# A change to a kernel

A Trainium2 kernel in raw Bass. Each change is traced through the code before it is run; then its result is given, and at the end why.

## The inputs

From the reference program:

~~~python
kernel_name = 'mk_perceiver_d2_seqx_r4_64f019'
~~~

The reference program's inputs, by name, type and shape:

~~~text
x: float32 [16, 64, 256]
ctx_1024: float32 [16, 256, 256]
mask_BxS2_ik0: int32 [16, 256]
L0_xattn_ln_l_w: float32 [256]
L0_xattn_ln_l_b: float32 [256]
L0_xattn_ln_c_w: float32 [256]
L0_xattn_ln_c_b: float32 [256]
L0_xattn_Wq: float32 [256, 1024]
L0_xattn_Wkv: float32 [256, 2048]
L0_xattn_Wo: float32 [1024, 256]
L0_xattn_bo: float32 [256]
L0_attn_wq: float32 [256, 64]
L0_attn_bq: float32 [64]
L0_attn_wqc: float32 [64, 128]
L0_attn_bqc: float32 [128]
L0_attn_wqr: float32 [256, 128]
L0_attn_bqr: float32 [128]
L0_attn_wkv: float32 [256, 64]
L0_attn_bkv: float32 [64]
L0_attn_wkr: float32 [256, 128]
L0_attn_bkr: float32 [128]
L0_attn_wkc: float32 [64, 128]
L0_attn_bkc: float32 [128]
L0_attn_wv: float32 [64, 256]
L0_attn_bv: float32 [256]
L0_attn_wo: float32 [256, 256]
L0_attn_bo: float32 [256]
L0_ffn_ln1_g: float32 [256]
L0_ffn_ln1_b: float32 [256]
L0_ffn_ln2_g: float32 [256]
L0_ffn_ln2_b: float32 [256]
L0_ffn_Wq: float32 [256, 256]
L0_ffn_Wk: float32 [256, 256]
L0_ffn_Wv: float32 [256, 256]
L0_ffn_Wo: float32 [256, 256]
L0_ffn_Wg: float32 [256, 8]
L0_ffn_W1: float32 [8, 256, 1024]
L0_ffn_b1: float32 [8, 1024]
L0_ffn_W2: float32 [8, 1024, 256]
L0_ffn_b2: float32 [8, 256]
L1_xattn_Wq: float32 [256, 256]
L1_xattn_bq: float32 [256]
L1_xattn_Wk: float32 [256, 256]
L1_xattn_bk: float32 [256]
L1_xattn_Wv: float32 [256, 256]
L1_xattn_bv: float32 [256]
L1_xattn_Wo: float32 [256, 256]
L1_xattn_bo: float32 [256]
L1_attn_W_Q: float32 [256, 256]
L1_attn_W_K: float32 [256, 256]
L1_attn_W_V: float32 [256, 256]
L1_attn_W_O: float32 [256, 256]
L1_ffn_k0: bool [512, 1024]
L1_ffn_k1: bool [1024, 1024]
L1_ffn_k2: bool [1024, 256]
L1_ffn_s0: float32 []
L1_ffn_s1: float32 []
L1_ffn_s2: float32 []
~~~

## The kernel

This version passes the check below. Parts that the changes do not touch are left out, as marked.

~~~python
from contextlib import ExitStack
import numpy as np
import concourse.bass as bass
from concourse import mybir
F32 = mybir.dt.float32
F32R = mybir.dt.float32r
BF16 = mybir.dt.bfloat16
U8 = mybir.dt.uint8
U32 = mybir.dt.uint32
I32 = mybir.dt.int32
ALU = mybir.AluOpType
ACT = mybir.ActivationFunctionType
AX_X = mybir.AxisListType.X
P = 128
B, N, D, S = 16, 64, 256, 256
T = B * N // P
KD = D // P
H = 16
INNER = 1024
VW = 66
XVW = 18
E, F = 8, 1024
FT = F // P
# ... lines 24 to 32 left out
COLS = {}
# ... lines 34 to 38 left out
def build(nc, a, out):
    with ExitStack() as ctx:
        at = [(nc.sbuf_base + 31) // 32 * 32]
        def sb(name, shape, dt=F32):
            size = int(np.prod(shape[1:])) * (1 if dt == U8 else 2 if dt == BF16 else 4)
            here = at[0]
            at[0] += (size + 31) // 32 * 32
            assert at[0] <= nc.sbuf_usable_end, (name, at[0])
            return nc.alloc_sbuf_tensor_at(name, shape, dt, offset=here)
        def sem(name):
            return ctx.enter_context(nc.semaphore(name))
        ps = ctx.enter_context(nc.psum_tensor("ps", [P, 8, 512], F32))
# ... lines 51 to 54 left out
        ident = cst[:, C_IDENT:C_IDENT + P]
        identb = sb("identb", [P, P], BF16)
        causalb = sb("causalb", [P, N], BF16)
# ... lines 58 to 65 stand in the diff
        maskT = sb("maskT", [P, B, 2])
        maskTi = sb("maskTi", [P, B, 2], I32)
        padneg = sb("padneg", [P, B, S], BF16)
        head_of = cst[:, C_HEAD:C_HEAD + 8]
        par_of = cst[:, C_PAR:C_PAR + 2]
# ... lines 71 to 89 left out
        def vec(name, i=0):
            at0, _ = COLS[name]
            return col[:, at0 + i:at0 + i + 1]
        gw = sb("gw", [P, T, 4])
        tri = nc.alloc_sbuf_tensor_at("tri", [P, P], BF16, offset=at[0])
# ... lines 95 to 119 left out
        before = sb("before", [P, P], BF16)
# ... lines 121 to 124 left out
        class X0:
# ... lines 126 to 128 left out
            latT = sb("x0latT", [P, KD, P])
# ... lines 130 to 136 left out
            pT = sb("x0pT", [P, 8, 512])
# ... lines 138 to 140 left out
            attT = sb("x0attT", [P, 8, P])
# ... lines 142 to 148 left out
        at[0] = mark
        h = sb("h", [P, D])
        h1_at = at[0]
        class SB:
            hT = sb("sa_hT", [P, KD, P])
            cqkvT = sb("cqkvT", [P, P])
            rope = sb("rope", [P, 4, P])
            qbd = [sb(f"sa_qbd{i}", [P, KD, 2, 2, N]) for i in range(3)]
# ... lines 157 to 164 stand in the diff
            attT = sb("sa_attT", [P, KD, P])
# ... lines 166 to 172 stand in the diff
        yg_at = mark1 + 4 * KD * F
        ew1 = [sb(f"ew{i}_1", [P, KD, F]) for i in range(NW)]
        ew2_at = at[0]
        ew2 = [sb(f"ew{i}_2", [P, FT, D]) for i in range(NW2)]
# ... lines 177 to 191 left out
        end_moe, at[0] = at[0], h1_at
# ... lines 193 to 197 left out
        at[0] = w_mla_at
# ... lines 199 to 201 left out
        at[0] = w_sq_at + 8 * D
# ... lines 203 to 205 left out
        at[0] = end_moe
        maskrow = nc.alloc_sbuf_tensor_at("maskrow", [P, B // 2, S], I32, offset=u_at)
        at[0] = mark1
# ... lines 209 to 228 left out
        at[0] = mark2
# ... lines 230 to 237 left out
        ld = {k: sem("ld_" + k) for k in ("x", "rest", "const", "x0q", "x0k", "x0v", "x0o", "mla", "sq0", "sq1", "xw", "pad", "wg", "b2", "zero")}
# ... lines 239 to 280 left out
        LEAD = 5
        ITEMS = [("mla", _t) for _t in range(LEAD)]
# ... lines 283 to 288 left out
        def is_mla(n):
            return 0 <= n < len(ITEMS) and ITEMS[n][0] == "mla"
        def mla_pair(n):
            return is_mla(n) and is_mla(n + 1)
        def is_ffn(n):
            return 0 <= n < len(ITEMS) and ITEMS[n][0] == "ffn"
        def routed(span, n):
            return span == 0 and n < 2 * T and is_ffn(n)
        ROWS = {(k, _t): n * T + _t for k, n in (("mla", 0), ("mlp", 5)) for _t in range(T)}
# ... lines 298 to 304 left out
        for _n in range(-2, 2 * T + 2):
# ... lines 306 to 333 left out
        def row_apply(dve, t, src, dsts, phase):
            idx, one = ROWS[phase, t], bass.ds(t, 1)
# ... lines 336 to 348 left out
            def bank(self, t, k):
                return self.banks[self.at[t, k] % len(self.banks)]
            def wait_emptied(self, eng, t, k):
                eng.wait_ge(*self.emptied[self.at[t, k]])
            def wait_filled(self, eng, t, k):
                eng.wait_ge(self.fill, self.at[t, k] + 1)
            def wait_free(self, pe, t, k):
                n = self.at[t, k] - len(self.banks)
                if n >= 0:
                    pe.wait_ge(*self.emptied[n])
        class SA:
            fill = sem("sa_fill")
            by_act = sem("sa_by_act")
            by_dve = sem("sa_by_dve")
            tri = sem("sa_tri")
            tables = sem("sa_tables")
            ready = sem("sa_ready")
            frame = sem("sa_frame")
            v_frame = sem("sa_v_frame")
            roped0 = sem("sa_roped0")
            roped = sem("sa_roped")
# ... lines 370 to 378 stand in the diff
            x_done = sem("sa_x_done")
        class C0:
            fill, by_act, by_dve = SA.fill, SA.by_act, SA.by_dve
            A_hi = sem("c0_A_hi")
            w_hi = sem("c0_w_hi")
            w_lo = sem("c0_w_lo")
# ... lines 385 to 388 left out
            exp = sem("c0_exp")
            clip = sem("c0_clip")
            pv = sem("c0_pv")
# ... lines 392 to 395 left out
        FILLS = [(("x0", 0), k) for k in ("cT0", "cT1", "K0", "K1", "lat", "K2", "K3", "q0", "q1", "A00", "A01", "A10", "A11", "v0", "v1", "A20", "A21", "A30", "A31")]
# ... lines 397 to 417 left out
        for _lo, _hi in SPANS:
            if _lo:
                FILLS += X1_FILLS
            for _n in range(_lo, _hi + (1 if _lo else 4)):
                def _at(m, *kinds):
                    return [(m, k) for k in kinds if _lo <= m < _hi]
                def _routed(m, k):
# ... lines 425 to 446 stand in the diff
        def bank_of(t, k):
            return RS.bank(("x0", t), k)
        def wait_emptied(eng, t, k):
            RS.wait_emptied(eng, ("x0", t), k)
        def wait_filled(eng, t, k):
            RS.wait_filled(eng, ("x0", t), k)
        def wait_bank(pe, t, k):
            RS.wait_free(pe, ("x0", t), k)
        S_BANK, PV_BANK = (4, 5), 6
# ... lines 456 to 558 left out
            def fill_T(t, pg):
                pe.wait_ge(C0.att, 2 * t + pg + 1)
                wait_bank(pe, t, f"T{pg}")
                dst = bank_of(t, f"T{pg}")
                for j in range(4):
                    last = nc.tensor.transpose(dst[:, j * P:j * P + P], g.att[:, 4 * pg + j, :], ident)
                last.then_inc(C0.fill, 1)
# ... lines 566 to 636 left out
            def q(t):
                wait_filled(act, t, "q0")
                nc.scalar.activation(g.qT[:, 0:4, :], bank_of(t, "q0"), ACT.Copy).then_inc(C0.by_act, 1)
# ... lines 640 to 648 left out
            def v(t, i):
                wait_filled(act, t, f"v{i}")
                nc.scalar.activation(g.v[:, i // 2, 0:8, 0:64], bank_of(t, f"v{i}").rearrange("p (h d) -> p h d", h=8), ACT.Copy).then_inc(C0.by_act, 1)
# ... lines 652 to 696 left out
        def self_tables(dve):
            nc.vector.tensor_copy(identb[:, :], ident).then_inc(setup, 1)
            nc.vector.tensor_copy(causalb[:, :], cst[:, C_CAUSAL:C_CAUSAL + N]).then_inc(setup, 1)
            nc.vector.tensor_reduce(row_is[:, :], ident.rearrange("p (r c) -> p c r", c=32)[:, 0:8, :], AX_X, ALU.add).then_inc(setup, 1)
# ... lines 701 to 704 left out
            for b in range(2):
                half = slice(64 * b, 64 * b + 64)
                nc.vector.memset(frame[half, (1 - b) * XVW:(1 - b) * XVW + XVW], 0.0)
                nc.vector.memset(frame[half, b * XVW:b * XVW + 16], 0.0)
                last = nc.vector.memset(frame[half, b * XVW + 16:b * XVW + XVW], 1.0)
# ... lines 710 to 722 stand in the diff
                xt = x[:, t, :]
# ... lines 724 to 740 left out
                nc.vector.tensor_scalar(g.cT[:, 1, :], bank_of(t, "cT1"), vec("ln_c_w", 1), vec("ln_c_b", 1), ALU.mult, ALU.add).then_inc(C0.by_dve, 1)
# ... lines 742 to 747 left out
            def q(t):
                wait_filled(dve, t, "q1")
                nc.vector.tensor_copy(g.qT[:, 4:8, :], bank_of(t, "q1")).then_inc(C0.by_dve, 1)
# ... lines 751 to 760 left out
            def v(t, i):
                wait_filled(dve, t, f"v{i}")
                nc.vector.tensor_copy(g.v[:, i // 2, 8:16, 0:64], bank_of(t, f"v{i}").rearrange("p (h d) -> p h d", h=8)).then_inc(C0.by_dve, 1)
# ... lines 764 to 773 left out
                nc.vector.tensor_copy(g.attT[:, 4:8, :], bank_of(t, "T1")).then_inc(C0.by_dve, 1)
# ... lines 775 to 868 left out
        class C1:
            fill, by_act, by_dve = SA.fill, SA.by_act, SA.by_dve
            w_hi = sem("c1_w_hi")
            w_lo = sem("c1_w_lo")
# ... lines 873 to 878 left out
            neg_hi = sem("c1_neg_hi")
            neg = sem("c1_neg")
            e_ps = sem("c1_e_ps")
            exp = sem("c1_exp")
# ... lines 883 to 885 left out
        class R1:
            def bank(t, k):
                return RS.bank(("x1", t), k)
            def wait_emptied(eng, t, k):
                RS.wait_emptied(eng, ("x1", t), k)
            def wait_filled(eng, t, k):
                RS.wait_filled(eng, ("x1", t), k)
            def wait_free(pe, t, k):
                RS.wait_free(pe, ("x1", t), k)
        Q1 = ps[:, 4:8, :]
        def pe_x1(pe):
            g = X1
            def fill_lat(t):
                pe.wait_ge(rn_done, ROW_BASE["x1"] + t + 1)
                R1.wait_free(pe, t, "lat")
                for i in range(KD):
                    last = nc.tensor.transpose(R1.bank(t, "lat")[:, i * P:i * P + P], h[:, i * P:i * P + P], ident)
                last.then_inc(C1.fill, 1)
            def fill_q(t):
                R1.wait_emptied(pe, t, "lat")
# ... lines 906 to 912 stand in the diff
                if i == 0:
                    if t == 0:
                        pe.wait_ge(C1.w_lo, 1)
# ... lines 916 to 922 left out
                last.then_inc(C1.fill, 1)
# ... lines 924 to 956 left out
            def fill_neg(t, b):
                pe.wait_ge(C1.neg, 2 * t + b + 1)
                R1.wait_free(pe, t, f"neg{b}")
                nc.tensor.transpose(R1.bank(t, f"neg{b}")[:, 0:N].bitcast(BF16), g.neg[b][:, :, :].rearrange("p r c -> p (r c)"), identb[:, :]).then_inc(C1.fill, 1)
            def exponents(t, b):
                R1.wait_emptied(pe, t, f"neg{b}")
                quad_free(t, b, True)
                for kt in range(2):
                    keys = slice(b * S + kt * P, b * S + kt * P + P)
                    for hf in range(2):
                        at0 = (2 * kt + hf) * P
# ... lines 968 to 975 left out
            def fill_pv(t, half):
# ... lines 977 to 983 left out
                for hd in range(8 * half, 8 * half + 8):
                    hf, r, par = hd // 8, hd // 2 % 4, hd % 2
                    for kt in range(2):
                        for b in range(2):
                            last = nc.tensor.matmul(R1.bank(t, "pv")[64 * b:64 * b + 64, hd * XVW:hd * XVW + XVW],
                                                    g.pT[:, b, kt, r, hf, par * N:par * N + N], g.v[t % 2][:, 2 * b + kt, hd, :],
                                                    start=(kt == 0), stop=(kt == 1), skip_group_check=True)
                if half == 1:
                    last.then_inc(C1.fill, 1)
            def fill_T(t):
                R1.wait_emptied(pe, t, "pv")
                R1.wait_free(pe, t, "T")
                for i in range(KD):
                    last = nc.tensor.transpose(R1.bank(t, "T")[:, i * P:i * P + P], g.att[:, i * P:i * P + P], ident)
                last.then_inc(C1.fill, 1)
            def fill_y(t):
# ... lines 1000 to 1006 stand in the diff
                fill_k(0, 1)
# ... lines 1008 to 1044 left out
            def k(t):
                R1.wait_filled(act, t, "k0")
                nc.scalar.activation(g.kT[t % 2][:, 0, :], R1.bank(t, "k0"), ACT.Identity, bias=vec("xbk", 0)).then_inc(C1.by_act, 1)
            def v(t):
                R1.wait_filled(act, t, "v0")
                nc.scalar.activation(g.v[t % 2][:, 0:2, :, 0:16], R1.bank(t, "v0").rearrange("p (k h d) -> p k h d", k=2, d=16), ACT.Copy).then_inc(C1.by_act, 1)
            def neg(t, b):
                R1.wait_filled(act, t, f"neg{b}")
                nc.scalar.activation(g.negT[b][:, :], R1.bank(t, f"neg{b}")[:, 0:N].bitcast(BF16), ACT.Copy).then_inc(C1.by_act, 1)
            def exps(t, b):
                act.wait_ge(C1.e_ps, 2 * t + b + 1)
                if t > 0:
                    R1.wait_filled(act, t - 1, "pv")
                for kt in range(2):
                    nc.scalar.activation(g.pT[:, b, kt, :, :, :].rearrange("p r f n -> p r (f n)"), Q1[:, :, kt * S:kt * S + S], ACT.Exp,
                                         bias=maskT[:, 2 * t + b, kt:kt + 1], scale=0.25).then_inc(C1.exp, 1)
# ... lines 1061 to 1107 left out
            def k(t):
                R1.wait_filled(dve, t, "k1")
                nc.vector.tensor_scalar(g.kT[t % 2][:, 1, :], R1.bank(t, "k1"), vec("xbk", 1), None, ALU.add).then_inc(C1.by_dve, 1)
            def v(t):
                R1.wait_filled(dve, t, "v1")
                nc.vector.tensor_copy(g.v[t % 2][:, 2:4, :, 0:16], R1.bank(t, "v1").rearrange("p (k h d) -> p k h d", k=2, d=16)).then_inc(C1.by_dve, 1)
# ... lines 1114 to 1196 left out
        def pe_self(pe, span, last):
# ... lines 1198 to 1205 left out
                    last = nc.tensor.transpose(RS.bank(n, "hT")[:, k * P:k * P + P], h[:, k * P:k * P + P], ident)
# ... lines 1207 to 1217 left out
                        last = nc.tensor.matmul(RS.bank(n, "rope")[:, i * P:i * P + P], w_mla[:, k, P + i * P:2 * P + i * P], g.hT[:, k, :],
                                                start=(k == 0), stop=(k == 1))
# ... lines 1220 to 1226 left out
            def fill_qk(n, what):
# ... lines 1228 to 1234 left out
                last.then_inc(SA.fill, 1)
            def fill_v(n):
# ... lines 1237 to 1239 left out
                else:
                    for k in range(KD):
                        last = nc.tensor.matmul(RS.bank(n, "v")[:, 0:D], g.hT[:, k, :], square(n)[:, k, 2, :], start=(k == 0), stop=(k == 1))
# ... lines 1243 to 1252 stand in the diff
                    pe.wait_ge(C0.exp, 8 * T)
                    pe.wait_ge(C0.att, 2 * T)
                if mla:
                    pe.wait_ge(SA.rope, ITEMS[n][1] + 1)
                else:
                    RS.wait_emptied(pe, n, "k")
                RS.wait_emptied(pe, n, "qkc" if mla else "q")
                causal = ITEMS[n][0] != "ffn"
                if causal:
                    for r in range(4):
                        nc.tensor.matmul(QS[:, r, 0:D], identb[:, :], causalb[:, :].rearrange("p (o n) -> p o n", o=1).broadcast_to((P, 4, N)),
# ... lines 1264 to 1301 stand in the diff
                for j in range(8):
                    r, par = divmod(j, 2)
                    for hf in range(2):
                        at_p = hf * P + par * N
                        last = nc.tensor.matmul(RS.bank(n, "pv")[64 * hf:64 * hf + 64, 2 * j * XVW:2 * j * XVW + 2 * XVW], g.pT[:, r, at_p:at_p + N],
                                                g.v[n % 3][:, 8 * hf + j, :, :].rearrange("p b d -> p (b d)"), start=True, stop=True, skip_group_check=True)
                last.then_inc(SA.fill, 1)
            def fill_T(n):
                RS.wait_emptied(pe, n, "pv")
                RS.wait_free(pe, n, "T")
                for k in range(KD):
                    last = nc.tensor.transpose(RS.bank(n, "T")[:, k * P:k * P + P], g.att[:, k * P:k * P + P], ident)
                last.then_inc(SA.fill, 1)
            def fill_y(n):
                RS.wait_emptied(pe, n, "T")
                RS.wait_free(pe, n, "y")
                for k in range(KD):
                    w = w_mlao[:, k, :] if ITEMS[n][0] == "mla" else square(n)[:, k, 3, :]
                    last = nc.tensor.matmul(RS.bank(n, "y")[:, 0:D], g.attT[:, k, :], w, start=(k == 0), stop=(k == 1))
                last.then_inc(SA.fill, 1)
# ... lines 1322 to 1327 left out
            def fill_router(n):
                RS.wait_emptied(pe, n, "mT")
                RS.wait_free(pe, n, "router")
                for k in range(KD):
                    last = nc.tensor.matmul(RS.bank(n, "router")[:, 0:E], g.mT[:, k, :], wg[:, k, 0:E], start=(k == 0), stop=(k == 1))
                last.then_inc(SA.fill, 1)
# ... lines 1334 to 1349 left out
            def keep_clock(bank, k):
                for _ in range(k):
                    nc.tensor.matmul(bank[:, 0:D], ident, w_sq[span][:, 0, 0, :], start=True, stop=True, skip_group_check=True)
# ... lines 1353 to 1377 left out
            else:
# ... lines 1379 to 1401 left out
                RS.wait_free(pe, ("x1", t), "pv")
# ... lines 1403 to 1406 left out
                x1_T(t)
                fill_qk(lo + 2, "q")
# ... lines 1409 to 1416 stand in the diff
                        scores(n + 1)
                    if n == hi - 3:
# ... lines 1419 to 1443 stand in the diff
                    if n == lo + 1:
                        fill_rope(n + 2)
                    if ahead:
# ... lines 1447 to 1452 left out
                else:
                    if ahead:
                        scores(n + 1)
                    begun = span == 1 and n == lo
                    if front and not begun:
# ... lines 1458 to 1489 stand in the diff
                    fill_hT(n + 3)
                if routed(span, n - 2):
                    fill_mT(n - 2)
                if routed(span, n - 3):
# ... lines 1494 to 1502 left out
        def act_self(act, span, last):
            lo, hi = SPANS[span]
            g = SB
            def hT(n):
# ... lines 1507 to 1517 left out
            def qkc(n):
# ... lines 1519 to 1523 left out
                nc.scalar.activation(g.kT[n % 3][:, 0, :], bank[:, P:2 * P], ACT.Gelu, bias=vec("bkc")).then_inc(SA.by_act, 1)
            def rope(n):
                act.wait_ge(SA.roped, ITEMS[n][1] + 1)
                for par in range(2):
                    nc.scalar.activation(g.qbd[n % 3][:, 1, :, par, :], g.rope[:, 0, :].rearrange("p (b n) -> p b n", b=2), ACT.Gelu, scale=par_of[:, par:par + 1])
                nc.scalar.activation(g.kT[n % 3][:, 1, :], g.rope[:, 2, :], ACT.Gelu).then_inc(SA.rope, 1)
            def q(n):
                RS.wait_filled(act, n, "q")
                for par in range(2):
# ... lines 1533 to 1551 stand in the diff
                attT_b = g.attT[:, :, :].rearrange("p k (b n) -> p k b n", b=2)
                if ITEMS[n][0] == "mla":
                    for k in range(KD):
                        last = nc.scalar.activation(attT_b[:, k, :, :], bank[:, k, :, :], ACT.Identity, bias=vec("bv0", k))
                else:
                    last = nc.scalar.activation(attT_b, bank, ACT.Copy)
                last.then_inc(SA.by_act, 1)
            def mT(n):
# ... lines 1560 to 1562 left out
                last.then_inc(SA.by_act, 1)
            if span == 0:
                act.wait_ge(SA.tables, 2)
# ... lines 1566 to 1569 left out
                rope(lo)
                hT(lo + 1)
                lat(lo + 1)
# ... lines 1573 to 1625 stand in the diff
                    mT(n - 2)
                if span == 0 and n in (2, 4):
                    expert_upper(act, 0, n // 2 - 1)
                if span == 1 and n == hi - 3:
                    ff_upper(act, 2)
                    ff_upper(act, 3)
                if span == 1 and lo + 2 <= n < lo + 6:
# ... lines 1633 to 1639 stand in the diff
            row_apply(dve, t, x[:, t, :], [h[:, :]], stage)
        def dve_self(dve, span, last):
            lo, hi = SPANS[span]
            g = SB
            def norm(n):
                stage, t = ITEMS[n]
                if n > lo:
                    RS.wait_filled(dve, n - 1, "hT")
                row_apply(dve, t, x[:, t, :], [u[:, t, :], h[:, :]] if stage == "ffn" else [h[:, :]], stage)
            def rotate(n):
                RS.wait_filled(dve, n, "rope")
                cos, sin = cst[:, C_COS:C_COS + P], cst[:, C_SIN:C_SIN + P]
                for i, (bias, tab) in enumerate((("bqr", cos), ("bqs", sin), ("bkr", cos), ("bks", sin))):
                    last = nc.vector.scalar_tensor_tensor(g.rope[:, i, :], RS.bank(n, "rope")[:, i * P:i * P + P], vec(bias), tab, ALU.add, ALU.mult)
                last.then_inc(SA.by_dve, 1)
                RS.wait_emptied(dve, n, "rope")
                nc.vector.tensor_tensor(g.rope[:, 0, :], g.rope[:, 0, :], g.rope[:, 1, :], ALU.add)
                nc.vector.tensor_tensor(g.rope[:, 2, :], g.rope[:, 2, :], g.rope[:, 3, :], ALU.add).then_inc(SA.roped, 1)
            def v(n):
                RS.wait_filled(dve, n, "v")
                dve.wait_ge(SA.v_frame, 3 * span + 3)
                for b in range(2):
# ... lines 1662 to 1679 stand in the diff
                    RS.wait_filled(dve, n - 1, "T")
                pv = RS.bank(n, "pv")[:, 0:H * XVW].rearrange("p (j b d) -> p j b d", j=8, b=2)
                rinv = g.rinv[:, :].rearrange("p (j b) -> p j b", b=2)
                nc.vector.reciprocal(rinv, pv[:, :, :, 16]).then_inc(SA.rinv, 1)
                dve.wait_ge(SA.rinv, n + 1)
                nc.vector.tensor_tensor(g.att[:, :].rearrange("p (b j d) -> p j b d", b=2, j=8), pv[:, :, :, 0:16],
                                        g.rinv[:, :].rearrange("p (j b o) -> p j b o", b=2, o=1).broadcast_to((P, 8, 2, 16)), ALU.mult).then_inc(SA.by_dve, 1)
# ... lines 1687 to 1716 left out
            else:
                dve_ff_start(dve)
# ... lines 1719 to 1737 stand in the diff
                if ahead:
# ... lines 1739 to 1741 left out
                if is_mla(n + 2):
# ... lines 1743 to 1756 stand in the diff
                        ff_split(dve, i)
# ... lines 1758 to 1760 left out
                final = n - hi if span == 0 else None
                if final == 1:
# ... lines 1763 to 1770 stand in the diff
                    moe_norm(n - 2)
                if final == -2:
# ... lines 1773 to 1980 left out
        def expert_upper(act, b, i):
# ... lines 1982 to 1985 left out
            nc.scalar.activation(ew2_hi[b % 2][:, sl, :], ew2[b % NW2][:, sl, :], ACT.Copy).then_inc(MO.w_hi, 1)
        def expert_lower(dve, b, i):
            sl = slice(NF * i, NF * i + NF)
            dve.wait_ge(MO.w_hi, NP * b + i + 1)
            nc.vector.tensor_tensor(ew2_lo[b % NW2][:, sl, :], ew2[b % NW2][:, sl, :], ew2_hi[b % 2][:, sl, :].bitcast(F32), ALU.subtract).then_inc(MO.w_lo, 1)
# ... lines 1991 to 2000 stand in the diff
                    pe.wait_ge(MO.gate, 1)
# ... lines 2002 to 2213 left out
            xT_hi = sem("ff_xT_hi")
# ... lines 2215 to 2238 left out
        def ff_rows(pe, t):
            pe.wait_ge(rn_done, ROW_BASE["mlp"] + t + 1)
            if t < 6:
                RS.wait_free(pe, ("ff", t), "T")
            else:
                RS.wait_emptied(pe, *FILLS[last_fill[t % 2]])
            for k in range(KD):
                last = nc.tensor.transpose(ff_bank(t)[:, k * P:k * P + P], fn[t % 2][:, k * P:k * P + P], ident)
            last.then_inc(SA.fill if t < 6 else FF.xT_ps, 1)
# ... lines 2248 to 2253 left out
        def ff_upper(act, t):
            i = t % 4
            if t < 6:
                RS.wait_filled(act, ("ff", t), "T")
            else:
                act.wait_ge(FF.xT_ps, t - 5)
            nc.scalar.activation(fxT[0][:, :, i * P:i * P + P], ff_bank(t)[:, 0:D].rearrange("p (k n) -> p k n", k=2), ACT.Copy).then_inc(FF.xT_hi, 1)
# ... lines 2261 to 2368 left out
        def _(sp):
            def whole(dst, src, s):
                sp.dma_start(dst, src).then_inc(s, 16)
            def weight(name):
                return a[name].rearrange("(k p) n -> p k n", p=P)
# ... lines 2374 to 2414 left out
            with sp.Fori(0, T // 2 - 1) as i:
                for s in range(2):
                    sp.wait_ge(ln_done, 2 * (2 * i + s) + 2)
                    ctx_tile(2 * i + s + 2, s)
# ... lines 2419 to 2426 stand in the diff
            nothing = padneg.rearrange("p b s -> p (b s)").bitcast(F32)
            for i, n in enumerate((8, 8, 7)):
                whole(moe_in.rearrange("(p r) d -> p (r d)", p=P)[:, 8 * D * i:8 * D * i + n * D], nothing[:, 0:n * D], ld["zero"])
            def rows_of(b):
                sp.wait_ge(MO.xT_ps, max(b - NG, 1))
                sp.dma_start(xg[b % NG][:, :], block_rows(moe_in, b)).then_inc(ld_xg[b % NG], 16)
            def expert_in(b):
                if b < E:
                    return slice(b, b + 1)
                sp.wait_ge(MO.owner, 1)
# ... lines 2437 to 2453 left out
            for b in range(NB):
# ... lines 2455 to 2466 left out
                else:
                    store_of(b - 1)
                    if b + NW - 1 < NB:
                        first_of(b + NW - 1)
                    if b + NW2 - 1 < NB:
# ... lines 2472 to 2477 stand in the diff
            store_of(NB - 1)
            for t in range(2, T):
                sp.wait_ge(C1.cT, t - 1)
                ctx_blocks(t, t % 2)
            sp.wait_ge(C1.x_done, T)
# ... lines 2483 to 2486 left out
            for c in range(4):
                sp.wait_ge(FF.y_free, 2 * c + 4)
                sp.dma_start(out_v[:, 2 * c:2 * c + 2, :], x[:, 2 * c:2 * c + 2, :]).then_inc(stored, 16)
# ... lines 2490 to 2493 left out
        def _(pool):
# ... lines 2495 to 2508 left out
        def _(act):
# ... lines 2510 to 2514 left out
            x1 = x1_tiles()
# ... lines 2516 to 2518 left out
        def _(dve):
# ... lines 2520 to 2551 left out
    half = lambda v: np.concatenate([v[64:], v[:64]])
# ... lines 2553 to 2580 left out
~~~

## The check

Each version is built for the chip and then run in the instruction-level simulator with its race detector on. The run must end, and the outputs must be finite and agree with the reference within bounds. A version can fail by a data race, a semaphore race, a deadlock, NaN or inf, wrong values, a read of memory that it has not written, or a refusal by the build. The simulator fills memory that was never written with NaN and refuses most reads of bytes that still belong to an earlier tile.

## Change 1, to the kernel above

~~~diff
--- before.py
+++ after.py
@@ -58,8 +58,6 @@
         one_row = sb("one_row", [P, P], BF16)
         frame = sb("frame", [P, 2 * XVW])
         pick_row = sb("pick_row", [P, 2, P], BF16)
-        pick_neg = sb("pick_neg", [P, 2, P], BF16)
-        causalTb = sb("causalTb", [P, N], BF16)
         bqc_par = sb("bqc_par", [P, 2])
         exp_next = sb("exp_next", [P, 1])
         row_is = sb("row_is", [P, 8])
@@ -157,8 +155,6 @@
             kT = [sb(f"sa_kT{i}", [P, KD, P]) for i in range(3)]
             v = [sb(f"sa_v{i}", [P, H, 2, XVW]) for i in range(3)]
             max = sb("sa_max", [P, 4, 4])
-            neg = sb("sa_neg", [P, 4, 32], BF16)
-            negT = sb("sa_negT", [P, P], BF16)
             pT = sb("sa_pT", [P, 4, D])
             rinv = sb("sa_rinv", [P, H])
             att = sb("sa_att", [P, D])
@@ -166,7 +162,9 @@
             mT = sb("sa_mT", [P, KD, P])
         u_at = at[0]
         u = sb("u", [P, T, D])
-        xw = sb("xw", [P, KD, 4, D])
+        xw_at = at[0]
+        xw = sb("xw", [P, 4, KD, D])
+        sa_P = [nc.alloc_sbuf_tensor_at(f"sa_P{i}", [P, 4, D], F32, offset=xw_at + 16 * D * i) for i in range(2)]
         ffs = sb("ffs", [P, 2])
         minus1 = sb("minus1", [P, 1])
         mark1 = at[0]
@@ -370,9 +368,7 @@
             rope = sem("sa_rope")
             s_ps = sem("sa_s_ps")
             max = sem("sa_max")
-            neg_hi = sem("sa_neg_hi")
-            neg = sem("sa_neg")
-            e_ps = sem("sa_e_ps")
+            shift = sem("sa_shift")
             exp = sem("sa_exp")
             rinv = sem("sa_rinv")
             x_bias = sem("sa_x_bias")
@@ -425,22 +421,23 @@
                     return [(m, k)] if routed(_lo, m) else []
                 def _ff(kind, *which):
                     return [(("ff", t), kind) for t in which] if _lo else []
-                FILLS += _at(_n, "neg")
                 if _lo and _n >= _hi - 3:
                     if _n == _hi - 3:
-                        FILLS += _at(_n + 2, "k", "q") + _at(_n - 1, "pv") + _ff("T", 0, 1) + _at(_n + 2, "v") + _at(_n - 1, "T", "y") + _ff("T", 2, 3)
+                        FILLS += _at(_n + 2, "k", "q") + _at(_n - 1, "pv") + _at(_n, "P0", "P1") + _ff("T", 0, 1) + _at(_n - 1, "T") + _at(_n + 2, "v") + _at(_n - 1, "y") + _ff("T", 2, 3)
+                    elif _n < _hi:
+                        f = 3 * (_n - _hi + 2)
+                        FILLS += _ff("h", f, f + 1) + _at(_n - 1, "pv") + _at(_n, "P0", "P1") + _at(_n - 1, "T") + _ff("h", f + 2) + _at(_n - 1, "y")
                     else:
-                        f = 3 * (_n - _hi + 2)
-                        FILLS += _ff("h", f, f + 1) + _at(_n - 1, "pv") + _ff("h", *range(f + 2, min(f + 3, FT))) + _ff("T", 4, 5) * (_n == _hi) + _at(_n - 1, "T", "y")
+                        FILLS += _ff("h", 6) + _at(_n - 1, "pv") + _ff("h", 7) + _at(_n - 1, "T") + _ff("T", 4, 5) + _at(_n - 1, "y")
                     continue
                 FILLS += _at(_n + 2, *(("lat", "rope", "qkc") if is_mla(_n + 2) else ("k", "q") if not _lo or _n > _lo else ())) + _at(_n - 1, "pv")
                 _early = mla_pair(_n + 2)
-                FILLS += _routed(_n - 3, "router") + _at(_n + 2, "v") + _at(_n + 3, "hT") * _early + _at(_n - 1, "T", "y")
+                FILLS += _at(_n, "P0", "P1") + _at(_n - 1, "T") + _at(_n + 2, "v") + _routed(_n - 3, "router") + _at(_n + 3, "hT") * _early + _at(_n - 1, "y")
                 FILLS += _at(_n + 3, "hT") * (not _early) + _routed(_n - 2, "mT") + _routed(_n - 3, "rank")
-        _more = [(n, "v") for n, (k, _) in enumerate(ITEMS) if k == "mla"] + [(n, k) for n, k in FILLS if k[0] == "A"]
+        _more = [(n, k) for n in range(3 * T) for k in ("v", "P1")] + [(n, k) for n, k in FILLS if k[0] == "A"]
         _more += [(("ff", t), "T") for t in range(6)]
         _more += [(("x1", t), k) for t in range(T) for k in ("q", "k1")]
-        RS = Ring([ps[:, i, :] for i in range(4)], FILLS, ("cT1", "q1", "K1", "K3", "v1", "v3", "v5", "v7", "T1", "rope", "k", "pv", "y", "y2", "router", "rank"),
+        RS = Ring([ps[:, i, :] for i in range(4)], FILLS, ("cT1", "q1", "K1", "K3", "v1", "v3", "v5", "v7", "T1", "rope", "pv", "y", "y2", "router", "rank"),
                   SA.fill, SA.by_act, SA.by_dve, _more)
         QS = ps[:, 4:8, :]
         last_fill = [max(n for n in range(len(FILLS)) if n % 4 == i) for i in range(4)]
@@ -710,13 +707,7 @@
             last.then_inc(SA.frame, 1)
             route_start(dve)
             dve.wait_ge(SA.tri, 1)
-            nc.vector.tensor_scalar(bqc_par[:, :], par_of, vec("bqc"), None, ALU.mult).then_inc(SA.tables, 1)
-            for b in range(2):
-                nc.vector.tensor_copy(causalTb[64 * b:64 * b + 64, :], tri[64 * b:64 * b + 64, 64 * b:64 * b + 64])
-                for hf in range(2):
-                    one = row_is[:, 2 * b + hf:2 * b + hf + 1], row_is[:, 4 + 2 * b + hf:5 + 2 * b + hf]
-                    last = nc.vector.tensor_tensor(pick_neg[:, hf, 64 * b:64 * b + 64], one[0].broadcast_to((P, N)), one[1].broadcast_to((P, N)), ALU.add)
-            last.then_inc(SA.tables, 1)
+            nc.vector.tensor_scalar(bqc_par[:, :], par_of, vec("bqc"), None, ALU.mult).then_inc(SA.tables, 2)
         def dve_x0(dve):
             g = X0
             def norm(t, part):
@@ -906,7 +897,7 @@
                 R1.wait_free(pe, t, "q")
                 for i in range(KD):
                     for k in range(KD):
-                        last = nc.tensor.matmul(R1.bank(t, "q")[:, i * P:i * P + P], xw[:, k, 0, i * P:i * P + P], g.latT[:, k, :],
+                        last = nc.tensor.matmul(R1.bank(t, "q")[:, i * P:i * P + P], xw[:, 0, k, i * P:i * P + P], g.latT[:, k, :],
                                                 start=(k == 0), stop=(k == KD - 1))
                 last.then_inc(C1.fill, 1)
             def fill_k(t, i):
@@ -1000,7 +991,7 @@
                 R1.wait_emptied(pe, t, "T")
                 R1.wait_free(pe, t, "y")
                 for k in range(KD):
-                    last = nc.tensor.matmul(R1.bank(t, "y")[:, 0:D], g.attT[:, k, :], xw[:, k, 3, :], start=(k == 0), stop=(k == KD - 1))
+                    last = nc.tensor.matmul(R1.bank(t, "y")[:, 0:D], g.attT[:, k, :], xw[:, 3, k, :], start=(k == 0), stop=(k == KD - 1))
                 last.then_inc(C1.fill, 1)
             def tiles():
                 fill_k(0, 0)
@@ -1243,10 +1234,8 @@
                 last.then_inc(SA.fill, 1)
             def scores(n):
                 mla = ITEMS[n][0] == "mla"
-                if n > lo + 1:
-                    pe.wait_ge(SA.exp, n - 1)
-                elif n > lo:
-                    pe.wait_ge(SA.max, n)
+                if n > lo:
+                    pe.wait_ge(SA.shift, n)
                 elif n > 0:
                     pe.wait_ge(C1.exp, 4 * T)
                 else:
@@ -1264,38 +1253,22 @@
                                          start=True, stop=False, skip_group_check=True)
                 for b in range(2):
                     for hf in range(2):
-                        at0 = (2 * b + hf) * N
+                        at0 = (2 * hf + b) * N
                         for r in range(4):
                             last = nc.tensor.matmul(QS[:, r, at0:at0 + N], g.qbd[n % 3][32 * r:32 * r + 32, hf, b, :, :].rearrange("p a n -> p (a n)"),
                                                     g.kT[n % 3][32 * r:32 * r + 32, hf, b * N:b * N + N], start=not causal, stop=True, skip_group_check=True)
                 last.then_inc(SA.s_ps, 1)
-            def fill_neg(n):
-                pe.wait_ge(SA.neg, n + 1)
-                RS.wait_free(pe, n, "neg")
-                nc.tensor.transpose(RS.bank(n, "neg")[:, 0:N].bitcast(BF16), g.neg[:, :, :].rearrange("p r c -> p (r c)"), identb[:, :]).then_inc(SA.fill, 1)
-            def exponents(n):
-                RS.wait_emptied(pe, n, "neg")
-                if n + 1 < hi:
-                    pe.wait_ge(SA.max, n + 2)
-                else:
-                    pe.wait_ge(SA.exp, n)
-                causal = ITEMS[n][0] != "ffn"
-                if causal:
-                    for r in range(4):
-                        nc.tensor.matmul(QS[:, r, 0:D], identb[:, :], causalTb[:, :].rearrange("p (o n) -> p o n", o=1).broadcast_to((P, 4, N)),
-                                         start=True, stop=False, skip_group_check=True)
-                for hf in range(2):
-                    for r in range(4):
-                        nc.tensor.matmul(QS[:, r, hf * P:hf * P + P], pick_neg[32 * r:32 * r + 32, hf, :], g.negT[32 * r:32 * r + 32, :],
-                                         start=not causal, stop=False, skip_group_check=True)
-                    for b in range(2):
-                        for r in range(4):
-                            last = nc.tensor.matmul(QS[64 * b:64 * b + 64, r, hf * P:hf * P + P], g.kT[n % 3][32 * r:32 * r + 32, hf, b * N:b * N + N],
-                                                    g.qbd[n % 3][32 * r:32 * r + 32, hf, b, :, :].rearrange("p a n -> p (a n)"),
-                                                    start=False, stop=True, skip_group_check=True)
-                last.then_inc(SA.e_ps, 1)
+            def fill_P(n, half):
+                if half == 0:
+                    pe.wait_ge(SA.exp, n + 1)
+                RS.wait_free(pe, n, f"P{half}")
+                for i in range(4):
+                    r, hf = 2 * half + i // 2, i % 2
+                    last = nc.tensor.transpose(RS.bank(n, f"P{half}")[:, i * P:i * P + P], sa_P[n % 2][:, r, hf * P:hf * P + P], ident)
+                last.then_inc(SA.fill, 1)
             def fill_pv(n):
-                pe.wait_ge(SA.exp, n + 1)
+                RS.wait_emptied(pe, n, "P0")
+                RS.wait_emptied(pe, n, "P1")
                 pe.wait_ge(SA.v_frame, 3 * span + 3)
                 RS.wait_emptied(pe, n, "v")
                 RS.wait_free(pe, n, "pv")
@@ -1409,8 +1382,6 @@
                 x1_y(t)
             for n in range(lo, hi + (4, 1)[span]):
                 here, ahead, front, back = lo <= n < hi, lo <= n + 1 < hi, n + 2 < hi, lo <= n - 1 < hi
-                if here:
-                    fill_neg(n)
                 if span == 1 and n >= hi - 3:
                     f = 3 * (n - hi + 2)
                     if ahead:
@@ -1419,25 +1390,32 @@
                         fill_qk(n + 2, "k")
                         fill_qk(n + 2, "q")
                         fill_pv(n - 1)
+                        fill_P(n, 0)
+                        fill_P(n, 1)
                         ff_rows(pe, 0)
                         ff_rows(pe, 1)
+                        fill_T(n - 1)
                         fill_v(n + 2)
-                    else:
+                        fill_y(n - 1)
+                        ff_rows(pe, 2)
+                        ff_rows(pe, 3)
+                    elif here:
                         ff_hidden(pe, f)
                         ff_hidden(pe, f + 1)
                         fill_pv(n - 1)
-                        if f + 2 < FT:
-                            ff_hidden(pe, f + 2)
-                        else:
-                            ff_rows(pe, 4)
-                            ff_rows(pe, 5)
-                    fill_T(n - 1)
-                    if here:
-                        exponents(n)
-                    fill_y(n - 1)
-                    if n == hi - 3:
-                        ff_rows(pe, 2)
-                        ff_rows(pe, 3)
+                        fill_P(n, 0)
+                        fill_P(n, 1)
+                        fill_T(n - 1)
+                        ff_hidden(pe, f + 2)
+                        fill_y(n - 1)
+                    else:
+                        ff_hidden(pe, f)
+                        fill_pv(n - 1)
+                        ff_hidden(pe, f + 1)
+                        fill_T(n - 1)
+                        ff_rows(pe, 4)
+                        ff_rows(pe, 5)
+                        fill_y(n - 1)
                     continue
                 if is_mla(n + 2):
                     fill_lat(n + 2)
@@ -1458,32 +1436,30 @@
                         fill_qk(n + 2, "k")
                     if front and not begun:
                         fill_qk(n + 2, "q")
-                    if span == 0 and hi - 2 <= n <= hi:
-                        RS.wait_free(pe, n - 1, "T")
-                        keep_clock(RS.bank(n - 1, "T"), 3 if n == hi - 2 else 2)
                     if back:
                         fill_pv(n - 1)
                 final = n - hi if span == 0 else None
-                if routed(span, n - 3):
-                    fill_router(n - 3)
+                if here:
+                    fill_P(n, 0)
+                    fill_P(n, 1)
                 if final == 1:
                     place(3)
                 if final == 2:
                     place(5)
+                if final in (-2, -1, 0):
+                    RS.wait_free(pe, n - 1, "T")
+                    keep_clock(RS.bank(n - 1, "T"), 4 if final == -1 else 3)
+                if back:
+                    fill_T(n - 1)
                 if front:
                     fill_v(n + 2)
+                if routed(span, n - 3):
+                    fill_router(n - 3)
                 early = mla_pair(n + 2)
                 if early:
                     fill_hT(n + 3)
-                if final == -1:
-                    RS.wait_free(pe, n - 1, "T")
-                    keep_clock(RS.bank(n - 1, "T"), 2)
                 if final == 0:
                     place(0)
-                if back:
-                    fill_T(n - 1)
-                if here:
-                    exponents(n)
                 if back:
                     fill_y(n - 1)
                 if not early and n + 3 < hi:
@@ -1533,19 +1509,17 @@
                     last = nc.scalar.activation(g.qbd[n % 3][:, :, :, par, :], RS.bank(n, "q")[:, 0:D].rearrange("p (k b n) -> p k b n", k=2, b=2), ACT.Copy,
                                                 scale=par_of[:, par:par + 1])
                 last.then_inc(SA.by_act, 1)
-            def v(n):
-                RS.wait_filled(act, n, "v")
-                act.wait_ge(SA.v_frame, 3 * span + 3)
-                for b in range(2):
-                    half = slice(64 * b, 64 * b + 64)
-                    last = nc.scalar.activation(g.v[n % 3][half, :, b, 0:16], RS.bank(n, "v")[half, 0:D].rearrange("p (h d) -> p h d", h=H), ACT.Copy)
-                last.then_inc(SA.by_act, 1)
-            def neg(n):
-                RS.wait_filled(act, n, "neg")
-                nc.scalar.activation(g.negT[:, :], RS.bank(n, "neg")[:, 0:N].bitcast(BF16), ACT.Copy).then_inc(SA.by_act, 1)
+            def k(n):
+                RS.wait_filled(act, n, "k")
+                nc.scalar.activation(g.kT[n % 3][:, :, :], RS.bank(n, "k")[:, 0:D].rearrange("p (k n) -> p k n", k=KD), ACT.Copy).then_inc(SA.by_act, 1)
             def exps(n):
-                act.wait_ge(SA.e_ps, n + 1)
-                nc.scalar.activation(g.pT[:, :, :], QS[:, :, 0:D], ACT.Exp, scale=0.25).then_inc(SA.exp, 1)
+                act.wait_ge(SA.shift, n + 1)
+                nc.scalar.activation(sa_P[n % 2][:, :, :], sa_P[n % 2][:, :, :], ACT.Exp, scale=0.25).then_inc(SA.exp, 1)
+            def pT_lower(n):
+                RS.wait_filled(act, n, "P0")
+                if n > lo:
+                    RS.wait_filled(act, n - 1, "pv")
+                nc.scalar.activation(g.pT[:, 0:2, :], RS.bank(n, "P0").rearrange("p (r k) -> p r k", r=2), ACT.Copy).then_inc(SA.by_act, 1)
             def attT(n):
                 RS.wait_filled(act, n, "T")
                 bank = RS.bank(n, "T")[:, 0:D].rearrange("p (b k n) -> p k b n", b=2, k=KD)
@@ -1573,53 +1547,60 @@
                 qkc(lo + 1)
                 hT(lo + 2)
                 rope(lo + 1)
+                exps(lo)
             else:
                 act.wait_ge(pool_setup, 9)
                 x1_neg, x1_attT, x1_exps = last
                 t = T - 1
                 hT(lo)
+                k(lo)
                 x1_neg(t, 0)
                 x1_attT(t - 1)
                 q(lo)
-                v(lo)
                 hT(lo + 1)
                 x1_neg(t, 1)
                 x1_exps(t, 0)
+                k(lo + 1)
                 q(lo + 1)
-                v(lo + 1)
                 hT(lo + 2)
                 x1_exps(t, 1)
+                k(lo + 2)
                 x1_attT(t)
                 q(lo + 2)
+                exps(lo)
             for n in range(lo, hi + (2, 1)[span]):
-                here, front, back = lo <= n < hi, n + 2 < hi, lo <= n - 1 < hi
-                if here:
-                    neg(n)
+                here, ahead, front, back = lo <= n < hi, n + 1 < hi, n + 2 < hi, lo <= n - 1 < hi
                 if span == 1 and n > hi - 3:
                     f = 3 * (n - hi + 2)
-                    for i in range(f, min(f + 3, FT)):
-                        ff_relu(act, i)
-                if span == 1 and n == hi:
-                    ff_upper(act, 4)
-                    ff_upper(act, 5)
+                    ff_relu(act, f)
+                    if here:
+                        ff_relu(act, f + 1)
                 if is_mla(n + 2):
                     lat(n + 2)
                     qkc(n + 2)
                     rope(n + 2)
-                    if mla_pair(n + 2):
-                        hT(n + 3)
                     nc.scalar.activation(exp_next[:, :], eps[:, 0:1], ACT.Exp)
-                elif front:
-                    if span == 0 or n > lo:
-                        q(n + 2)
-                    if span == 1 and n == hi - 3:
-                        ff_upper(act, 0)
-                        ff_upper(act, 1)
-                    v(n + 2)
+                elif front and (span == 0 or n > lo):
+                    k(n + 2)
+                    q(n + 2)
+                if here:
+                    pT_lower(n)
+                if span == 1 and n == hi - 3:
+                    ff_upper(act, 0)
+                    ff_upper(act, 1)
+                if span == 1 and n == hi:
+                    ff_relu(act, FT - 1)
                 if back:
                     attT(n - 1)
-                if here:
-                    exps(n)
+                if mla_pair(n + 2):
+                    hT(n + 3)
+                if span == 1 and hi - 3 < n < hi:
+                    ff_relu(act, 3 * (n - hi + 2) + 2)
+                if span == 1 and n == hi:
+                    ff_upper(act, 4)
+                    ff_upper(act, 5)
+                if ahead:
+                    exps(n + 1)
                 if n + 3 < hi and not mla_pair(n + 2):
                     hT(n + 3)
                 if routed(span, n - 2):
@@ -1633,7 +1614,7 @@
                     for i in range(2):
                         act_ff_weights(act, 2 * (n - lo - 2) + i)
         def self_begin(dve, span):
-            nc.vector.memset(SB.neg[:, :, :], 0.0).then_inc(SA.ready, 1)
+            dve.sem_inc(SA.ready, 1)
             if span == 1:
                 R1.wait_filled(dve, T - 1, "lat")
             stage, t = ITEMS[SPANS[span][0]]
@@ -1662,18 +1643,23 @@
                     half = slice(64 * b, 64 * b + 64)
                     last = nc.vector.tensor_copy(g.v[n % 3][half, :, b, 0:16], RS.bank(n, "v")[half, 0:D].rearrange("p (h d) -> p h d", h=H))
                 last.then_inc(SA.by_dve, 1)
-            def k(n):
-                RS.wait_filled(dve, n, "k")
-                nc.vector.tensor_copy(g.kT[n % 3][:, :, :], RS.bank(n, "k")[:, 0:D].rearrange("p (k n) -> p k n", k=KD)).then_inc(SA.by_dve, 1)
+            def pT_upper(n):
+                RS.wait_filled(dve, n, "P1")
+                if n > lo:
+                    RS.wait_filled(dve, n - 1, "pv")
+                nc.vector.tensor_copy(g.pT[:, 2:4, :], RS.bank(n, "P1").rearrange("p (r k) -> p r k", r=2)).then_inc(SA.by_dve, 1)
             def maximum(n):
                 dve.wait_ge(SA.s_ps, n + 1)
                 nc.vector.tensor_reduce(g.max[:, :, :], QS[:, :, 0:D].rearrange("p r (f k) -> p r f k", f=4), AX_X, ALU.max).then_inc(SA.max, 1)
                 dve.wait_ge(SA.max, n + 1)
-                if n > lo:
-                    RS.wait_filled(dve, n - 1, "neg")
-                nc.vector.tensor_scalar(g.neg[:, :, 0:4], g.max[:, :, :], -1.0, None, ALU.mult).then_inc(SA.neg_hi, 1)
-                dve.wait_ge(SA.neg_hi, n + 1)
-                nc.vector.scalar_tensor_tensor(g.neg[:, :, 4:8], g.max[:, :, :], -1.0, g.neg[:, :, 0:4], ALU.mult, ALU.subtract).then_inc(SA.neg, 1)
+                if n > 1:
+                    RS.wait_filled(dve, n - 2, "P1")
+                if span == 1 and n == lo:
+                    RS.wait_filled(dve, ("x1", T - 1), "q")
+                if span == 1 and n == lo + 1:
+                    RS.wait_filled(dve, ("x1", T - 1), "y")
+                nc.vector.tensor_tensor(sa_P[n % 2][:, :, :].rearrange("p r (f k) -> p r f k", f=4), QS[:, :, 0:D].rearrange("p r (f k) -> p r f k", f=4),
+                                        g.max[:, :, :].rearrange("p r (f o) -> p r f o", o=1).broadcast_to((P, 4, 4, N)), ALU.subtract).then_inc(SA.shift, 1)
             def attend(n):
                 RS.wait_filled(dve, n, "pv")
                 if n > lo:
@@ -1719,19 +1705,18 @@
                 x1_maximum, x1_attend, x1_residual = last
                 t = T - 1
                 x1_maximum(t, 0)
-                k(lo)
                 x1_attend(t - 1)
                 norm(lo + 1)
                 x1_maximum(t, 1)
+                v(lo)
                 norm(lo + 2)
                 x1_residual(t - 1)
-                k(lo + 1)
-                k(lo + 2)
+                v(lo + 1)
                 x1_attend(t)
                 maximum(lo)
                 x1_residual(t)
             for n in range(lo, hi + (4, 1)[span]):
-                ahead, front, back = lo <= n + 1 < hi, n + 2 < hi, lo <= n - 1 < hi
+                here, ahead, front, back = lo <= n < hi, lo <= n + 1 < hi, n + 2 < hi, lo <= n - 1 < hi
                 if span == 1 and n == hi - 3:
                     ff_norm(dve, 0)
                     ff_norm(dve, 1)
@@ -1743,14 +1728,16 @@
                     if mla_pair(n + 2):
                         norm(n + 3)
                     rotate(n + 2)
-                elif front and (span == 0 or n > lo):
-                    k(n + 2)
                 if back:
                     attend(n - 1)
+                if here:
+                    pT_upper(n)
                 if span == 1 and n == hi - 3:
                     for i in range(2):
                         ff_lower(dve, i)
                         ff_norm(dve, 2 + i)
+                if front:
+                    v(n + 2)
                 if span == 1 and n > hi - 3:
                     f = 3 * (n - hi + 2)
                     for i in range(f + 1, min(f + 3, FT)):
@@ -1763,8 +1750,6 @@
                     moe_norm(n - 2)
                 if routed(span, n - 4) or routed(span, n - 3):
                     route_slot_top(dve, n - 4 if routed(span, n - 4) else None, n - 3 if routed(span, n - 3) else None)
-                if is_mla(n + 2):
-                    v(n + 2)
                 if n + 3 < hi and not mla_pair(n + 2):
                     norm(n + 3)
                 if routed(span, n - 2) and final != 1:
@@ -1991,10 +1976,10 @@
         def x1_weights_upper(act):
             act.wait_ge(ld["xw"], 64)
             act.wait_ge(MO.h_ps, NP * (NB - NW + 1))
-            nc.scalar.activation(X1.w_hi[:, :, :, :], xw[:, :, 1:3, :], ACT.Copy).then_inc(C1.w_hi, 1)
+            nc.scalar.activation(X1.w_hi[:, :, :, :], xw[:, 1:3, :, :].rearrange("p w k d -> p k w d"), ACT.Copy).then_inc(C1.w_hi, 1)
         def x1_weights_lower(dve):
             dve.wait_ge(C1.w_hi, 1)
-            nc.vector.tensor_tensor(X1.w_lo[:, :, :, :], xw[:, :, 1:3, :], X1.w_hi[:, :, :, :].bitcast(F32), ALU.subtract).then_inc(C1.w_lo, 1)
+            nc.vector.tensor_tensor(X1.w_lo[:, :, :, :], xw[:, 1:3, :, :].rearrange("p w k d -> p k w d"), X1.w_hi[:, :, :, :].bitcast(F32), ALU.subtract).then_inc(C1.w_lo, 1)
         def pe_moe(pe):
             def gates_T(i):
                 if i == 0:
@@ -2419,8 +2404,6 @@
             sp.wait_ge(C0.x_done, T)
             sp.wait_ge(pool_setup, 8)
             whole(b2[0:E, :], a["L0_ffn_b2"], ld["b2"])
-            for i, w in enumerate(("Wq", "Wk", "Wv", "Wo")):
-                whole(xw[:, :, i, :], weight("L1_xattn_" + w), ld["xw"])
             for e in range(NW):
                 expert_first(e, slice(e, e + 1))
                 expert_second(e, slice(e, e + 1))
@@ -2472,6 +2455,10 @@
                         second_of(b + NW2 - 1)
                 if b + PLACED + NG < NB:
                     rows_of(b + PLACED + NG)
+                if b == 9:
+                    RS.wait_filled(sp, 2 * T - 1, "P1")
+                    for i, w in enumerate(("Wq", "Wk", "Wv", "Wo")):
+                        whole(xw[:, i, :, :], weight("L1_xattn_" + w), ld["xw"])
                 if b in (NB - 3, NB - 2):
                     sp.wait_ge(MO.pad, 2)
                     ctx_blocks(b - NB + 3, b - NB + 3)
~~~

### Trace

1. Hunks in order:
 - Drops `pick_neg`, `causalTb`, `sa_neg`, `sa_negT`.
 - Turns `xw` into `[P, 4, KD, D]` and lays `sa_P0`, `sa_P1` over it.
 - Replaces `neg_hi`, `neg`, `e_ps` by `SA.shift`.
 - Rewrites FILLS: "neg" goes, "P0" and "P1" come. "v" moves to DVE, "k" to ACT.
 - `SA.tables` gets one increment of 2.
 - Re-indexes `xw` in fill_q and fill_y.
 - scores waits on shift and swaps its column order.
 - fill_P replaces fill_neg and exponents. fill_pv gets new waits.
 - Reorders the PE, ACT and DVE loops.
 - self_begin has `sem_inc` in place of a memset.
 - Re-indexes the x1 weight splits.
 - Moves the `xw` loads to `b == 9`.

2. Bytes of the overlay. Each `xw` slot is 2*256*4 = 2048 bytes, 8192 in all. `sa_P` is 4*256*4 = 4096 bytes at `xw_at + 16 * D * i` = +0 and +4096. So `sa_P[0]` covers Wq and Wk, `sa_P[1]` covers Wv and Wo. Both stay inside `xw`. SBUF use shrinks.

3. Values. Scores go to column `(2 * hf + b) * N` with rows (par, n). The transpose of `[:, r, hf*P:hf*P+P]` gives rows (b, key) and columns (par, n). fill_P half 0, i = 0..3, writes (r,hf) = (0,0),(0,1),(1,0),(1,1) at i*128. The copy `"p (r k) -> p r k", r=2` therefore lands at `pT[:, r, hf*128 + par*64 + n]`, which fill_pv reads with `at_p = hf * P + par * N`. The maximum is per row and per (r, hf, b), one softmax group, and pv divides by its own sum. The causal block repeats every 64 columns, so swapping blocks keeps it right. The other batch is removed by the zero halves of `v`. Values agree.

4. Legality. Each transpose is fp32 128x128, four to a 2 KiB bank. The subtraction takes one PSUM tensor (QS) and one SBUF tensor (`max` broadcast) and writes fp32 to SBUF; the Trainium skill's PSUM page forbids only two PSUM inputs. ACT and DVE read P0 and P1 from different banks. The views have three free dims.

5. QS reuse. scores(n) waits `SA.shift, n`. Maximum(n-1) makes the count n after its last QS read, and exps no longer touches QS. scores(16) waits `C1.exp, 4 * T`. Any surviving wait on `SA.exp` is stronger than shift. No bank collision here.

6. `sa_P` reuse. Maximum(2) waits for fill P1 of item 0, whose transposes follow those of P0, and fill_P(0) waited `SA.exp, 1`. So PE and ACT are both finished with slot 0. In-place exps(n) waits shift n+1. Closed.

7. Ring order, span 0, trip n = 6 (mla, since item 8 is). FILLS: lat8, rope8, qkc8, pv5, P0(6), P1(6), T5, v8, router3, hT9, y5 (hT9 on the other side of y5 if not early), then mT4, rank3. PE issues the same list. ACT releases lat8, qkc8, P0(6), T5, hT9, mT4. DVE releases rope8, pv5, P1(6), v8, then router and y in lines partly left out. For an mla trip: lat, rope, qkc; ACT does lat, qkc, then P0, T, hT, and DVE does rope, pv, P1, v. Counts match where printed. "v" and "P1" are in `_more` for all 3T = 24 items, and "k" has left the DVE list.

8. Ring order, span 1 tail (hi = 24). n = 21: ACT does k, q, P0, then T; DVE does pv, P1, ff T0, T1, v23, the order of FILLS. n = 22: h0, h1, pv, P0, P1, T, h2, y; ACT does relu 0, relu 1, P0, T, relu 2. n = 23 is the same with f = 3. n = 24: h6, pv, h7, T, ff T4, T5, y; ACT does relu 6, relu 7, T, upper 4, upper 5. Both agree. The last trip indexes no missing P fill.

9. Is there a cycle? PE in trip n: scores(n+1) needs maximum(n), done by DVE a trip before. P0(n) needs exps(n), issued by ACT at the end of trip n-1 or before the loop. pT_lower(n) needs pv(n-1), filled just before P0(n). P1(n) needs the fill four back, k(n+2) or rope(n+2), whose reader comes earlier in its queue. exps(n+1) needs maximum(n+1) in DVE trip n, which needs scores(n+1) and, for n > 0, the fill P1 of item n-1, which PE issues a trip before. T(n-1) needs attend(n-1), ahead of pT_upper(n). No cycle in the printed lines.

10. The span 1 head: k moves to ACT and v to DVE around x1 fills. ACT now runs hT(lo), k(lo), x1_neg(t,0), where the old DVE order had k(lo) before x1 pv. X1_FILLS is left out, so exact agreement cannot be shown; nothing printed contradicts it. FILLS gives v(lo+2) in trip lo, and DVE's `if front: v(n+2)` supplies it.

11. `xw` against `sa_P`. SP at b = 9 waits for P1 of item 15 before loading, so every span 0 reader is finished. The "8, 8, 7" zero stores give 23 rows per partition, consistent with NB = 23, so b = 9 occurs. The four loads give 64, which x1_weights_upper waits for. That wait stands on ACT near the end of its expert blocks, so it does not hold SP back at b = 9. In span 1, maximum(16) waits x1 "q" of tile 7, the last Wq reader; Wk was copied off by the splits, the DVE one ordered after `C1.w_hi`, and PE waits `C1.w_lo` before the x1 fills, which DVE in turn waits for. Maximum(17) waits x1 "y" of tile 7, the last Wo reader, and PE issues `x1_y(t)` before its loop. Closed.

12. `pT` is now written by two engines, halves 0:2 and 2:4, each after pv(n-1). fill_pv waits for both P0 and P1 emptied. Closed.

13. `SA.tables` reaches 2 from one instruction. ACT waits for 2 and needs `bqc_par`, which that instruction writes. The Trainium skill's overview says compute semaphores go by 1. Nothing printed shows a refusal of 2.

14. `dve.sem_inc(SA.ready, 1)`: the memset it replaces completed after earlier DVE work. The Trainium skill's PSUM page warns that a sequencer-only increment is no completion signal. Whether the waiters on SA.ready rely on DVE having left the X0 buffers is in lines left out. It stays open.

15. `sa_P[0]` is first written at maximum(0), while X0 memory, starting at `mark`, may reach `xw`. The old `xw` load waited `C0.x_done`. scores(0) waits `C0.exp, 8 * T` and `C0.att, 2 * T`, which covers the exp and attend work; whether a later X0 read touches that range depends on X0 sizes and PE order that are left out. A race is possible but not shown.

16. Weighing: layout, ring order, slot reuse and weight reload close in the printed lines. The riskiest new access is the `sa_P` overlay on `xw`, closed by the P1, "q" and "y" waits. Residual risk is a race from step 14 or 15, then a builder view of the increment by 2. The forecast is a pass with moderate confidence.

Verdict before the run: it passes the check (chance of passing: 64 in 100).

### Result

The version passed the check. It also gave the right result on a Trainium2 chip.

## Why change 1 passed

A near version failed with a data race:

~~~text
PsumBankConflict: PSUM bank conflict (core 0): PE WRITE(ps) and the earlier DVE READ(ps) both use PSUM bank 1, partitions 0-31, and nothing orders them: the earlier instruction is DVE instruction #1336 and engine PE is only synchronized with DVE instructions through #1335.
Prior Instruction I-6293 : DVE TensorTensor wait:S[ff_xT_hi]>=1 out=[dt.float32r@fxT1_248_set:[[1024, 128], [512, 2], [1, 128]]] in=[dt.float32@ps_set+512:[[4096, 128], [1, 256]], dt.float32@fxT0_247_set:[[1024, 128], [512, 2], [1, 128]]] op=AluOpType.subtract  update:S[sa_by_dve]++1
[cut]
~~~

From that version to this one:

~~~diff
--- before.py
+++ after.py
@@ -1733,10 +1733,10 @@
                 if here:
                     pT_upper(n)
-                if front:
-                    v(n + 2)
                 if span == 1 and n == hi - 3:
                     for i in range(2):
                         ff_lower(dve, i)
                         ff_norm(dve, 2 + i)
+                if front:
+                    v(n + 2)
                 if span == 1 and n > hi - 3:
                     f = 3 * (n - hi + 2)
~~~

The easiest place to break is the release order at `n == hi - 3`. The ring lets PE reuse a bank once a count on `SA.by_dve` is reached, and those counts follow `FILLS`. There the order is `_ff("T", 0, 1)`, `_at(_n - 1, "T")`, `_at(_n + 2, "v")`, `_at(_n - 1, "y")`. DVE must therefore read out ff T0 and T1 before v(n+2). It does: the `ff_lower(dve, i)` loop stands before `if front: v(n + 2)`.

The near version ran v first. PE had already filled T0, T1, T and v, so v could finish and supply the increment meant for ff T0. Fill y stands four after T0 and so takes its bank. PE then passed its wait for that bank one DVE increment early. The message fits: the prior DVE instruction is the subtract on `fxT1`, `fxT0`, reading `ps_set+512` (bank 1) after `ff_xT_hi`>=1, which is the first `ff_lower`, and PE is ordered only through #1335. That the PE write is y is likely; the message does not name it.

Before the change, non-mla v was released by ACT and k(n+2) by DVE before these T fills, so the trap was absent. The deciding rule, counts in fill order, comes from the code and the message.

The trace in hindsight. The forecast was right. Step 8 decided it: "DVE does pv, P1, ff T0, T1, v23, the order of FILLS". Step 7 is false in "router3" and "mT4, rank3": `ITEMS` starts with `LEAD = 5` mla items, 0 to 4, and `routed` needs `is_ffn`, so trip 6 has none of these fills. Step 9 is too broad where it names k(n+2) or rope(n+2) as the fill four before P1(n): that holds only in trips that make those fills. In trips 22 and 23 of span 1 it is ff h 0 and h 3, whose reader `ff_relu(act, f)` also comes earlier in its queue, so no cycle arises there. Steps 10, 14 and 15 rested on left-out lines (`X1_FILLS`, the waiters on `SA.ready`, X0 sizes). The pass shows no race from those in the checker, and the builder takes the increment by 2 of step 13. The chip run gave the right result but does not prove the absence of a race.

To carry over. When a release moves to another engine in a ring whose waits are counts on one semaphore per engine, compare that engine's release order with the fill list in every special trip, since a swap lets one release stand in for another.
